# A change to a kernel

A Trainium2 kernel in Tile for eight cores. Each change is traced through the code before it is run; then its result is given, and at the end why.

## The inputs

From the reference program:

~~~python
kernel_name = 'mk_xattn_seq_d1_seqx_r4_669047'
~~~

The reference program's inputs, by name, type and shape, before any split over the cores:

~~~text
x: bfloat16 [32, 256, 320]
ctx_2048: bfloat16 [32, 120, 512]
fside_S_0: bfloat16 [256]
L0_xattn_W_q: bfloat16 [320, 320]
L0_xattn_W_k: bfloat16 [512, 320]
L0_xattn_W_v: bfloat16 [512, 320]
L0_xattn_W_k_ip: bfloat16 [512, 320]
L0_xattn_W_v_ip: bfloat16 [512, 320]
L0_xattn_W_out: bfloat16 [320, 320]
L0_xattn_b_out: bfloat16 [320]
~~~

## The kernel

This version passes the check below. Parts that the changes do not touch are left out, as marked.

~~~python
import numpy as np
import concourse.bass as bass
from concourse import mybir
from concourse.kernels.custom_comms.operand import get_peer_info
from concourse.libnrt import PhysicalAddress, logical_to_physical_core_id
AF = mybir.ActivationFunctionType
ALU = mybir.AluOpType
AX = mybir.AxisListType
BF = mybir.dt.bfloat16
F32 = mybir.dt.float32
NB, S, C, T, TX, E, H = 4, 256, 320, 120, 116, 512, 20
def input_shard_spec():
    c = ("core_a", "core_b", "hbm")
    return {"x": (c, None, None), "ctx_2048": (c, None, None)}
def _const_tables():
    p = np.arange(128)
    tab = np.zeros((128, 34), np.float32)
    for hl in range(8):
        tab[:, hl * 4 : 4 + hl * 4] = (p // 16 == hl)[:, None]
    tab[:, 32] = (p % 32) < 16
    tab[:, 33] = (p % 32) >= 16
    return tab
def kernel(tc, ins, outs):
# ... lines 24 to 29 left out
    tab_d = nc.inline_tensor(_const_tables(), name="tab")
    ET = mybir.EngineType
    LO, HI = float(2.0**-60), float(2.0**60)
    LAST = NB - 1
    with (
        tc.sbuf_pool(name="const", bufs=1) as cp,
        tc.sbuf_pool(name="pp", bufs=12) as ppool,
        tc.sbuf_pool(name="small", bufs=2) as sm,
        tc.psum_pool(name="psS", bufs=2) as psS,
        tc.psum_pool(name="psU", bufs=2) as psU,
        tc.psum_pool(name="psW", bufs=2) as psW,
    ):
        tab = cp.tile([128, 34], F32, name="tabs")
        hm = tab[:, 0:32]
        idn = cp.tile([128, 128], BF, name="idn")
        ones = cp.tile([128, 128], BF, name="ones")
        xs = cp.tile([128, 8, 384], BF, name="xs")
        ctxs = cp.tile([128, NB, E], BF, name="ctxs")
        Wq = cp.tile([128, 3, 384], BF, name="Wq")
        Wk = cp.tile([128, 4, 384], BF, name="Wk")
        Wv = cp.tile([128, 4, C], BF, name="Wv")
        Wki = cp.tile([128, 4, 384], BF, name="Wki")
        Wvi = cp.tile([128, 4, 384], BF, name="Wvi")
        Wo = cp.tile([128, 3, C], BF, name="Wo")
        Wpc = cp.tile([128, NB, C], BF, name="Wpc")
        bob = cp.tile([128, C], BF, name="bob")
        msk = cp.tile([128, 2], BF, name="msk")
        mh = cp.tile([128, 1], F32, name="mh")
        msk32 = cp.tile([128, 2], F32, name="msk32")
        xT = cp.tile([128, NB, 3, S], BF, name="xT")
        qT = cp.tile([128, NB, 3, S], BF, name="qT")
        ctxT = cp.tile([128, NB, 4, T], BF, name="ctxT")
        kE = cp.tile([128, NB, 3, TX], BF, name="kE")
        kO = cp.tile([128, NB, 3, TX], BF, name="kO")
        G = cp.tile([128, NB, T], BF, name="G")
        V = cp.tile([128, NB, H, 21], BF, name="V")
        rnip = cp.tile([128, 16], F32, name="rnip")
        ipx = cp.tile([16, E], BF, name="ipx")
        ipT = cp.tile([128, 4, 16], BF, name="ipT")
        kipb = cp.tile([128, 3, NB, 32], BF, name="kipb")
        vipb = cp.tile([128, 3, NB, 80], BF, name="vipb")
        aip = cp.tile([128, NB, 2, 80], F32, name="aip")
        comb = [cp.tile([128, 2, 512], BF, name=f"comb{i}") for i in range(2)]
        res = cp.tile([128, 8, C], BF, name="res")
        gath = cp.tile([128, NB, 7, 2 * C], BF, name="gath")
        rmx = cp.tile([128, 2, 2, H], F32, name="rmx")
        rmn = cp.tile([128, 2, 2, H], F32, name="rmn")
        good = cp.tile([128, 4 * H], BF, name="good")
        goodb = cp.tile([128, 4 * H], BF, name="goodb")
        flag = cp.tile([1, 1], F32, name="flag")
        flags = cp.tile([1, 8], F32, name="flags")
        fsum = cp.tile([1, 1], F32, name="fsum")
        fint = cp.tile([1, 1], mybir.dt.int32, name="fint")
        xsf = xs[:].rearrange("p q c -> p (q c)")[:, 0 : 8 * C]
        res2 = xsf.rearrange("p (q c) -> p q c", c=C)
        gath2 = cp.tile([128, 7, 8 * C], BF, name="gath2")
        def kview(w):
            return w[:, :].rearrange("(k p) c -> p k c", p=128)
        def load_x(b, eng):
            eng.dma_start(
                out=xs[:, 2 * b : 2 * b + 2, 0:C],
                in_=x[b].rearrange("(st p) c -> p st c", p=128),
            )
# ... lines 93 to 99 left out
        warm = cp.tile([128, 512], BF, name="warm")
# ... lines 101 to 139 left out
        for cb in comb:
# ... lines 141 to 144 left out
        def wtile(shape, dt, name):
            return psW.tile(shape, dt, name=name, tag="W")
        def utile(shape, dt, name):
            return psU.tile(shape, dt, name=name, tag="U")
        def prep_ctxT(b):
            ct = wtile([128, 4, 128], BF, "ct")
            for k in range(4):
                nc.tensor.transpose(
                    ct[:, k, 0:T], ctxs[0:T, b, k * 128 : (k + 1) * 128], idn[0:T, 0:T]
                )
            yield
            nc.scalar.copy(ctxT[:, b, :, :], ct[:, :, 0:T])
        def prep_xT(b):
            xt = wtile([128, 3, S], BF, "xt")
            for k in range(3):
                for st in range(2):
                    nc.tensor.transpose(
                        xt[:, k, st * 128 : (st + 1) * 128],
                        xs[:, 2 * b + st, k * 128 : (k + 1) * 128],
                        idn[:],
                    )
            yield
            nc.vector.tensor_copy(xT[:, b, :, :], xt[:])
        def prep_q(b, js, eng="act"):
            qp = wtile([128, 2, S], F32, "qp")
            for i, j in enumerate(js):
                for k in range(3):
                    nc.tensor.matmul(
                        qp[:, i, :],
                        lhsT=Wq[:, k, j * 128 : (j + 1) * 128],
                        rhs=xT[:, b, k, :],
                        start=k == 0,
                        stop=k == 2,
                    )
            yield
            dst = qT[:, b, js[0] : js[-1] + 1, :]
            if eng == "act":
                nc.scalar.mul(dst, qp[:, 0 : len(js), :], 0.25)
            else:
                nc.vector.tensor_scalar(dst, qp[:, 0 : len(js), :], 0.25, None, op0=ALU.mult)
        def prep_kG(b, js=(0, 1, 2), withG=True, split=False):
            kp = wtile([128, 4, 128], F32, "kp")
            n = len(js)
# ... lines 188 to 216 left out
        def prep_vc(b):
            nc.gpsimd.tensor_tensor(
                V[0:TX, b, :, 17:21],
                G[0:TX, b, TX:T].unsqueeze(1).to_broadcast([TX, H, 4]),
                rnip[0:TX, 4 * b : 4 * b + 4].unsqueeze(1).to_broadcast([TX, H, 4]),
                op=ALU.mult,
            )
            yield
        def prep_v(b):
            vp = wtile([128, 512], F32, "vp")
            for k in range(4):
                nc.tensor.matmul(
                    vp[0:TX, 0:C],
                    lhsT=ctxT[:, b, k, 0:TX],
                    rhs=Wv[:, k, :],
                    start=k == 0,
                    stop=k == 3,
                )
            yield
            nc.scalar.copy(
                V[0:TX, b, :, 0:16], vp[0:TX, 0:C].rearrange("p (h d) -> p h d", d=16)
            )
        def prep_rnip():
            junk = sm.tile([16, E], BF, name="junk", bufs=1)
            n2 = sm.tile([16, 1], F32, name="n2", bufs=1)
            nc.scalar.activation(junk[:], ipx[:], AF.Square, accum_out=n2[:])
            rn = sm.tile([16, 1], F32, name="rn", bufs=1)
            nc.vector.tensor_scalar(n2[:], n2[:], 1e-24, None, op0=ALU.max)
            nc.gpsimd.tensor_tensor(rn[:], n2[:], mh[0:16], op=ALU.pow)
            dg = sm.tile([16, 16], F32, name="dg", bufs=1)
# ... lines 247 to 249 left out
            on32 = sm.tile([16, 128], F32, name="on32", bufs=1)
# ... lines 251 to 256 left out
        def prep_ipT():
            it = wtile([128, 4, 16], BF, "it")
            for k in range(4):
                nc.tensor.transpose(
                    it[:, k, :], ipx[:, k * 128 : (k + 1) * 128], idn[0:16, 0:16]
                )
            yield
            nc.vector.tensor_copy(ipT[:], it[:])
        def prep_ip(which):
            W = (Wki, Wvi)[which]
# ... lines 267 to 277 left out
            for j in range(3):
# ... lines 279 to 295 left out
                )
        def prep_wa(b):
            wp = wtile([128, 512], F32, "wp")
            for j in range(3):
                kk = 128 if j < 2 else 64
                nc.tensor.matmul(
                    wp[0:80, 0:C],
                    lhsT=vipb[0:kk, j, b, :],
                    rhs=Wo[0:kk, j, :],
                    start=j == 0,
                    stop=j == 2,
                )
            for st in range(2):
                for j in range(3):
                    n = 32 if j < 2 else 16
                    o = C + st * 80 + j * 32
                    nc.tensor.matmul(
                        wp[:, o : o + n],
                        lhsT=qT[:, b, j, st * 128 : (st + 1) * 128],
                        rhs=kipb[:, j, b, 0:n],
                        start=True,
                        stop=True,
                    )
            yield
            nc.scalar.copy(Wpc[0:80, b, :], wp[0:80, 0:C])
            nc.scalar.copy(
                aip[:, b, :, :], wp[:, C : C + 160].rearrange("p (s f) -> p s f", s=2)
            )
        def heat(n, mk=None):
            hp = (mk or utile)([128, 512], F32, "hp")
            for _ in range(n):
                nc.tensor.matmul(
                    hp[:], lhsT=warm[:, 0:128], rhs=warm[:], start=True, stop=True
                )
        Pa, Wa, Pt, St, Sp = {}, {}, {}, {}, {}
# ... lines 331 to 345 left out
        def unit_S(b, u):
            sp = psS.tile([128, 2, 2, S], F32, name="sp", tag="S")
            if b < LAST or u == 2:
                uu = 4 if b == LAST else u
                for pr in range(2):
                    for i in range(2):
                        slot = 2 * uu + i
                        j, rg = slot // 4, 32 * (slot % 4)
                        nc.tensor.matmul(
                            sp[0:TX, i, pr, :],
                            lhsT=(kE, kO)[pr][rg : rg + 32, b, j, :],
                            rhs=qT[rg : rg + 32, b, j, :],
                            start=True,
                            stop=True,
                        )
            else:
                st, r0 = u // 3, 2 * ((u % 3) % 2)
                for jj in range(2):
                    for pr in range(2):
                        for i in range(2):
                            rg = 32 * (r0 + i)
                            nc.tensor.matmul(
                                sp[0:TX, i, jj, pr * 128 : pr * 128 + 128],
                                lhsT=(kE, kO)[pr][rg : rg + 32, b, jj, :],
                                rhs=qT[rg : rg + 32, b, jj, st * 128 : st * 128 + 128],
                                start=True,
                                stop=True,
                            )
            Sp[b, u] = sp
        def unit_exp(b, u):
            P = ppool.tile([128, 4, S], BF, name="P")
            po = P[0:TX]
            if b < LAST or u == 2:
                po = po.rearrange("p (i r) s -> p i r s", r=2)
            else:
                po = po.rearrange("p (i r) s -> p i r s", i=2)
            nc.scalar.activation(po, Sp[b, u][0:TX], AF.Exp)
            Pt[b, u] = P
            for h, st, ix in unit_heads(b, u):
                Pa[b, h, st] = P[(slice(0, TX),) + ix[1:]]
        def unit_U(b, u, heads=None):
            P = Pt[b, u]
            W = ppool.tile([128, 4, S], BF, name="W", bufs=10)
            for i in range(2):
                up = psU.tile([128, 2, S], F32, name="up", tag="U")
                nc.tensor.matmul(
                    up[0:TX],
                    lhsT=G[0:TX, b, 0:TX],
                    rhs=P[0:TX, 2 * i : 2 * i + 2, :],
                    start=True,
                    stop=True,
                )
                nc.vector.tensor_tensor(
                    W[0:TX, 2 * i : 2 * i + 2, :],
                    up[0:TX],
                    P[0:TX, 2 * i : 2 * i + 2, :],
                    op=ALU.mult,
                )
            for h, st, ix in heads or unit_heads(b, u):
                Wa[b, h, st] = W[(slice(0, TX),) + ix[1:]]
        def new_stats(b):
            for nm, sh in (("lu", [128, 2, 2, H]), ("rq", [128, 2, H]),
                           ("g", [128, 2, H, 4]), ("gm", [128, 2, H]), ("es", [128, 2, H])):
                St[b, nm] = sm.tile(sh, F32, name=nm)
        def pv_mm(b, pv, st, hs):
            for h in hs:
                nc.tensor.matmul(
                    pv[:, h * 22 : h * 22 + 21],
                    lhsT=Pa[b, h, st],
                    rhs=V[0:TX, b, h, :],
                    start=True,
                    stop=True,
                )
                nc.tensor.matmul(
                    pv[:, h * 22 + 21 : h * 22 + 22],
                    lhsT=Wa[b, h, st],
                    rhs=ones[0:TX, 0:1],
                    start=True,
                    stop=True,
                )
        def norms(b, pvv, ss, pool, later=False):
            lu, rq = St[b, "lu"], St[b, "rq"]
            rl, qm = lu[:, 0, ss, :], lu[:, 1, ss, :]
            rq = rq[:, ss, :]
            nc.vector.tensor_scalar(qm, pvv[:, :, :, 21], 1e-38, None, op0=ALU.max)
            if pool:
                nc.gpsimd.tensor_tensor(
                    rq, qm, mh[:].unsqueeze(2).to_broadcast([128, ss.stop - ss.start, H]), op=ALU.pow
                )
            else:
                nc.scalar.activation(rq, qm, AF.Ln)
                nc.scalar.activation(rq, rq, AF.Exp, scale=-0.5)
            nc.vector.reciprocal(rl, pvv[:, :, :, 16])
            def fin():
                nc.vector.scalar_tensor_tensor(
                    rq, in0=rl, scalar=1e12, in1=rq, op0=ALU.mult, op1=ALU.min
                )
            if later:
                return fin
            fin()
        def fin_pv(b, st):
            if st == 0:
                new_stats(b)
                St[b, "pvs"] = sm.tile([128, 2, 440], F32, name="pvs")
            pv = wtile([128, 512], F32, "pv")
            pv_mm(b, pv, st, range(H))
            yield
            nc.scalar.copy(St[b, "pvs"][:, st, :], pv[:, 0:440])
        def fin_st1(b, pool=False):
            norms(b, St[b, "pvs"][:].rearrange("p s (h e) -> p s h e", e=22), slice(0, 2), pool)
            check_acc(b)
            yield
        def fin_st2(b, eng):
            lu, rq, g = (St[b, nm] for nm in ("lu", "rq", "g"))
            pvv = St[b, "pvs"][:].rearrange("p s (h e) -> p s h e", e=22)
            eng.tensor_tensor(
                g[:], pvv[:, :, :, 17:21], rq[:].unsqueeze(3).to_broadcast([128, 2, H, 4]), op=ALU.mult
            )
            gf = g[:].rearrange("p s h n -> p s (h n)")
            eng.tensor_tensor(gf, gf, aip[:, b, :, :], op=ALU.add)
            for st in range(2):
                nc.gpsimd.tensor_tensor(
                    comb[b % 2][:, st, 0:C].rearrange("p (h d) -> p h d", d=16),
                    pvv[:, st, :, 0:16],
                    lu[:, 0, st, :].unsqueeze(2).to_broadcast([128, H, 16]),
                    op=ALU.mult,
                )
            yield
        def fin_ch1b(b, eng):
            g, gm = St[b, "g"], St[b, "gm"]
            nc.vector.tensor_reduce(gm[:], g[:], axis=AX.X, op=ALU.max)
            eng.tensor_tensor(
                g[:], g[:], gm[:].unsqueeze(3).to_broadcast([128, 2, H, 4]), op=ALU.subtract
            )
            yield
        def check_acc(b):
            lu = St[b, "lu"]
            nc.vector.tensor_tensor(rmx[:], rmx[:], lu[:], op=ALU.max)
            nc.vector.tensor_tensor(rmn[:], rmn[:], lu[:], op=ALU.min)
        def fin_ch1(b, eng, ss=slice(0, 2)):
            g, gm = St[b, "g"][:, ss], St[b, "gm"][:, ss]
            gf = g.rearrange("p s h n -> p s (h n)")
            eng.tensor_tensor(gf, gf, aip[:, b, ss, :], op=ALU.add)
            yield
            nc.vector.tensor_reduce(gm, g, axis=AX.X, op=ALU.max)
            eng.tensor_tensor(
                g, g, gm.unsqueeze(3).to_broadcast([128, ss.stop - ss.start, H, 4]), op=ALU.subtract
            )
        def fin_ch2(b, eng, ss=slice(0, 2), mid=None):
            n = ss.stop - ss.start
            g, es = St[b, "g"][:, ss], St[b, "es"][:, ss]
            nc.scalar.activation(g, g, AF.Exp)
            nc.vector.tensor_reduce(es, g, axis=AX.X, op=ALU.add)
            nc.vector.reciprocal(es, es)
            if mid:
                mid()
            if eng is nc.vector and n == 1:
                nc.vector.scalar_tensor_tensor(
                    comb[b % 2][:, ss, 384:464].rearrange("p s (h n) -> p s h n", n=4),
                    in0=es.unsqueeze(3).to_broadcast([128, n, H, 4]),
                    scalar=msk32[:, ss],
                    in1=g,
                    op0=ALU.mult,
                    op1=ALU.mult,
                )
                return
            eng.tensor_tensor(
                es, es, msk[:, ss].unsqueeze(2).to_broadcast([128, n, H]), op=ALU.mult
            )
            eng.tensor_tensor(
                comb[b % 2][:, ss, 384:464].rearrange("p s (h n) -> p s h n", n=4),
                g,
                es.unsqueeze(3).to_broadcast([128, n, H, 4]),
                op=ALU.mult,
            )
            yield
        def fin_tp(b, act=False):
            cb = comb[b % 2]
            tp = wtile([128, 2, 4, 128], BF, "tp")
            for st in range(2):
                for k in range(3):
                    nc.tensor.transpose(
                        tp[:, st, k, :], cb[:, st, k * 128 : (k + 1) * 128], idn[:]
                    )
                nc.tensor.transpose(tp[:, st, 3, :], cb[:, st, 384:512], idn[:])
            yield
            ts = sm.tile([128, 2, 4, 128], BF, name="ts")
            (nc.scalar.copy if act else nc.vector.tensor_copy)(ts[:], tp[:])
            St[b, "tsA"] = ts[:, :, 0:3, :]
            St[b, "tsB"] = ts[:, :, 3, :]
        def fin_tpA(b, sts=(0, 1), act=False, mk=None):
            cb = comb[b % 2]
            tp = (mk or wtile)([128, 2, 3, 128], BF, "tpA")
            for st in sts:
                for k in range(3):
                    nc.tensor.transpose(
                        tp[:, st, k, :], cb[:, st, k * 128 : (k + 1) * 128], idn[:]
                    )
            yield
            if (b, "tsA") not in St or len(sts) == 2:
                St[b, "tsA"] = sm.tile([128, 2, 3, 128], BF, name="tsA", bufs=1)
            ts = St[b, "tsA"]
            ss = slice(sts[0], sts[-1] + 1)
            (nc.scalar.copy if act else nc.vector.tensor_copy)(ts[:, ss], tp[:, ss])
        def fin_tpB(b, sts=(0, 1), act=False, mk=None):
            cb = comb[b % 2]
            tp = (mk or wtile)([128, 2, 128], BF, "tpB")
            for st in sts:
                nc.tensor.transpose(tp[0:81, st, :], cb[:, st, 384:465], idn[:])
            yield
            if (b, "tsB") not in St or len(sts) == 2:
                St[b, "tsB"] = sm.tile([128, 2, 128], BF, name="tsB", bufs=1)
            ts = St[b, "tsB"]
            ss = slice(sts[0], sts[-1] + 1)
            (nc.scalar.copy if act else nc.vector.tensor_copy)(ts[0:81, ss], tp[0:81, ss])
        def fp_res(b, st, fp):
            for k in range(3):
                n = min(128, C - k * 128)
                nc.tensor.matmul(
                    fp[:, k * 128 : k * 128 + n],
                    lhsT=xT[:, b, k, st * 128 : (st + 1) * 128],
                    rhs=idn[:, 0:n],
                    start=k == 0,
                    stop=False,
                )
        def fp_text(b, st, fp, first=False):
            for k in range(3):
                kk = 128 if k < 2 else 64
                nc.tensor.matmul(
                    fp[:, 0:C],
                    lhsT=St[b, "tsA"][0:kk, st, k, :],
                    rhs=Wo[0:kk, k, :],
                    start=first and k == 0,
                    stop=False,
                )
        def fp_ip(b, st, fp):
            nc.tensor.matmul(
                fp[:, 0:C],
                lhsT=St[b, "tsB"][0:81, st, :],
                rhs=Wpc[0:81, b, :],
                start=False,
                stop=True,
            )
        def fin_fp(b, st):
            fp = wtile([128, 512], F32, "fp")
            pool = b < LAST
            if not pool:
                fp_res(b, st, fp)
            fp_text(b, st, fp, pool)
            fp_ip(b, st, fp)
            yield
            if pool:
                fpc = sm.tile([128, C], F32, name="fpc", bufs=1)
                nc.scalar.copy(fpc[:], fp[:, 0:C])
                nc.gpsimd.tensor_tensor(
                    res[:, 2 * b + st, :], fpc[:], xs[:, 2 * b + st, 0:C], op=ALU.add
                )
            else:
                nc.scalar.copy(res[:, 2 * b + st, :], fp[:, 0:C])
        def fin_fpx(b, st):
            fp = wtile([128, 512], F32, "fp")
            fp_res(b, st, fp)
            fp_text(b, st, fp)
            fp_ip(b, st, fp)
            yield
            nc.scalar.copy(res2[:, 2 * b + st, :], fp[:, 0:C])
        groups = [list(range(8))]
        def phys_of(arm, r):
            lg = arm.logical - arm.logical % 8 + r
            ph = logical_to_physical_core_id(lg, arm.node_id_4, trn_type="TRN2")
            return PhysicalAddress.from_phys(ph, node_id=arm.node_id_4)
        def exchange(cc, sem, slots, mine, store):
            for arm in tc.SwitchCoreId([ET.Pool, ET.SP], n=128):
                rank = arm.logical % 8
                root = phys_of(arm, 0)
                if rank == 0:
                    total = 0
                    for r in range(1, 8):
                        src = phys_of(arm, r)
                        total += bin(get_peer_info(src, root).peer_dma_mask).count("1")
                    cc.wait_entry_barrier(synchronizes=[slots])
                    cc.wait_inc(sem, total, acquire=[slots])
                    store()
                else:
# ... lines 630 to 637 left out
                    )
        def send(cc, b, sts=(0, 1), sem=None):
            ss = slice(sts[0], sts[-1] + 1)
            cs = slice(sts[0] * C, (sts[-1] + 1) * C)
            mine = res[:, 2 * b + sts[0] : 2 * b + sts[-1] + 1, :]
            def store():
                ob = out.rearrange("(r b) (st p) c -> b p r st c", b=NB, p=128)[b]
                nc.sync.dma_start(out=ob[:, 0, ss], in_=mine)
                if len(sts) == 1:
                    nc.sync.dma_start(out=ob[:, 1:8, sts[0], :], in_=gath[:, b, :, cs])
                else:
                    for r in range(1, 8):
                        nc.sync.dma_start(
                            out=ob[:, r, ss],
                            in_=gath[:, b, r - 1, cs].rearrange("p (st c) -> p st c", c=C),
                        )
            exchange(
                cc,
                cc.sems[b] if sem is None else cc.sems[sem],
                gath[:, b, :, cs],
                mine.rearrange("p s c -> p (s c)"),
                store,
            )
            yield
        def check_send(cc):
            nc.vector.tensor_scalar(
                goodb[:], rmx[:].rearrange("p a s h -> p (a s h)"), HI, None, op0=ALU.is_le
            )
            nc.vector.scalar_tensor_tensor(
                good[:],
                in0=rmn[:].rearrange("p a s h -> p (a s h)"),
                scalar=LO,
                in1=goodb[:],
                op0=ALU.is_ge,
                op1=ALU.mult,
            )
            cq = wtile([128, 512], F32, "cq")
            nc.tensor.matmul(
                cq[0:1, 0 : 4 * H], lhsT=ones[:, 0:1], rhs=good[:], start=True, stop=True
            )
            nc.vector.tensor_reduce(flag[:], cq[0:1, 0 : 4 * H], axis=AX.X, op=ALU.add)
            cc.remote_dma_broadcast_einops(
                flags[:], flag[:], remote_sem=cc.sems[NB], repeat="R p f -> S p (R f)"
            )
        def check_recv(cc):
            cc.wait_inc(cc.sems[NB], 16, acquire=[flags[:]])
            nc.vector.tensor_reduce(fsum[:], flags[:], axis=AX.X, op=ALU.add)
            nc.vector.tensor_copy(fint[:], fsum[:])
        def run(t):
            for _ in t:
                pass
        def exact_P(b, u):
            P = ppool.tile([128, 4, S], BF, name="P")
            for st in range(2):
                sl = slice(st * 128, (st + 1) * 128)
                sp = psS.tile([128, 2, 512], F32, name="spx", tag="S")
                for i in range(2):
                    slot = 2 * u + i
                    j, rg = slot // 4, 32 * (slot % 4)
                    for pr in range(2):
                        nc.tensor.matmul(
                            sp[:, i, pr * TX : (pr + 1) * TX],
                            lhsT=qT[rg : rg + 32, b, j, sl],
                            rhs=(kE, kO)[pr][rg : rg + 32, b, j, :],
                            start=True,
                            stop=True,
                        )
                spv = sp[:, :, 0 : 2 * TX].rearrange("p i (r t) -> p i r t", t=TX)
                nm = sm.tile([128, 2, 2], F32, name="nm")
                nc.vector.tensor_reduce(nm[:], spv, axis=AX.X, op=ALU.max)
                nc.vector.tensor_scalar(nm[:], nm[:], -1.0, None, op0=ALU.mult)
                Px = sm.tile([128, 4, TX], BF, name="Px")
                for i in range(2):
                    for r in range(2):
                        nc.scalar.activation(
                            Px[:, 2 * i + r, :], spv[:, i, r, :], AF.Exp, bias=nm[:, i, r : r + 1]
                        )
                pt = wtile([128, 4, 128], BF, "pt")
                for h in range(4):
                    nc.tensor.transpose(pt[0:TX, h, :], Px[:, h, :], idn[:])
                nc.vector.tensor_copy(P[0:TX, :, sl], pt[0:TX])
            Pt[b, u] = P
            heads = [
                (4 * u + h, st, (slice(None), h, slice(st * 128, st * 128 + 128)))
                for h in range(4)
                for st in range(2)
            ]
            for h, st, ix in heads:
                Pa[b, h, st] = P[(slice(0, TX),) + ix[1:]]
            unit_U(b, u, heads)
        def exact_path(cc):
            for b in range(NB):
                for u in range(5):
                    exact_P(b, u)
                for t in (
                    fin_pv(b, 0),
                    fin_pv(b, 1),
                    fin_st1(b, True),
                    fin_st2(b, nc.gpsimd),
                    fin_ch1b(b, nc.gpsimd),
                    fin_ch2(b, nc.gpsimd),
                    fin_tpA(b),
                    fin_tpB(b),
                    fin_fpx(b, 0),
                    fin_fpx(b, 1),
                ):
                    run(t)
            def store():
                ob = out.rearrange("(r b) (st p) c -> p r (b st) c", b=NB, p=128)
                nc.sync.dma_start(out=ob[:, 0], in_=res2)
                for r in range(1, 8):
                    nc.sync.dma_start(
                        out=ob[:, r],
                        in_=gath2[:, r - 1, :].rearrange("p (q c) -> p q c", c=C),
                    )
            exchange(
                cc,
                cc.sems[NB + 1],
                gath2[:],
                xsf,
                store,
            )
        ev, held = {}, []
        def add(t, *slots):
            for n, ph in slots:
                ev.setdefault((n, ph), []).append(t)
        def warmup(n):
            while len(held) >= 2:
                run(held.pop(0))
            heat(n, wtile)
        hot = {}
        def phase(n, ph):
            for t in ev.get((n, ph), []):
                if ph == "C":
                    if n in hot:
                        warmup(hot[n])
                    while len(held) >= 2:
                        run(held.pop(0))
                    held.append(t)
                next(t, None)
                if ph != "C" and t in held and t.gi_frame is None:
                    held.remove(t)
        def pe(t, n, *more):
            add(t, (n, "C"), (n + 1, "A"), *more)
        add(prep_rnip(), (1, "B"), (3, "C"), (4, "A"))
        pe(prep_v(0), 1)
        pe(prep_ipT(), 1)
        add(prep_vc(0), (4, "B"))
        for b in range(1, NB):
            n0 = 5 * (b - 1)
            pe(prep_ctxT(b), max(n0 - 1, 0))
            pe(prep_xT(b), n0)
            pe(prep_kG(b), n0 + 1)
            pe(prep_q(b, (0, 1)), n0 + 2)
            if b == 1:
                pe(prep_ip(0), 2)
                pe(prep_ip(1), 3)
            add(prep_vc(b), (n0 + 6, "B"))
            pe(prep_v(b), n0 + 3)
            pe(prep_q(b, (2,)), n0 + 4)
            pe(prep_wa(b - 1), n0 + 4)
        pe(prep_wa(LAST), 5 * NB - 6)
        with tc.collective(
            replica_groups=groups, shared_outs=[gath[:], gath2[:], flags[:]], sems=NB + 3
        ) as cc:
            for b in range(LAST):
                n0 = 5 * (b + 1)
                fast = b == LAST - 1
                eng = nc.gpsimd
                pe(fin_pv(b, 0), n0)
                m = n0 + (0 if fast else 1)
                pe(fin_pv(b, 1), m)
                add(fin_st1(b), (m + 1, "B"))
                if fast:
                    add(fin_st2(b, nc.vector), (m + 2, "B"))
                    add(fin_ch1b(b, nc.vector), (m + 2, "B"))
                    add(fin_ch2(b, nc.gpsimd), (m + 3, "A"))
                    t = fin_tp(b, True)
                    add(t, (m + 3, "C"), (m + 4, "A"))
                    pe(fin_fp(b, 0), m + 4)
                else:
                    add(fin_st2(b, eng), (m + 2, "A"))
                    m += 3
                    add(fin_ch1b(b, eng), (m, "B"))
                    m += 1
                    add(fin_ch2(b, eng), (m, "B"))
                    m += 1
                    pe(fin_tp(b), m)
                    pe(fin_fp(b, 0), m + 1)
                    m += 1 if b == LAST - 2 else 2
                    pe(fin_fp(b, 1), m)
                    add(send(cc, b), (m + 1, "B"))
            with tc.manual_schedule(engines={ET.PE, ET.Activation, ET.DVE}):
                U = [(n // 5, n % 5) for n in range(5 * NB)]
                heat(7)
                run(prep_ctxT(0))
                run(prep_xT(0))
                heat(1)
                run(prep_kG(0, (0,), True, True))
                run(prep_q(0, (0,), "dve"))
                heat(1)
                unit_S(*U[0])
                unit_S(*U[1])
                unit_exp(*U[0])
                run(prep_kG(0, (1, 2), False))
                run(prep_q(0, (1, 2), "dve"))
                s0, s1 = slice(0, 1), slice(1, 2)
                def uh(u, st):
                    return [h for h, t, _ in unit_heads(LAST, u) if t == st]
                def vw(pv):
                    return pv[:, 0:440].rearrange("p (s h e) -> p s h e", s=1, e=22)
                def bc(t, n):
                    return t.unsqueeze(3).to_broadcast([128, 1, H, n])
                def cbv(ss):
                    return comb[LAST % 2][:, ss, 0:C].rearrange("p s (h d) -> p s h d", d=16)
                def ops(ss, pvv, ve, ge):
                    st = ss.start
                    sd = St[LAST, "lu"], St[LAST, "rq"][:, ss, :], St[LAST, "g"][:, ss]
                    lu, rq, g = sd
                    rl, qm = lu[:, 0, ss, :], lu[:, 1, ss, :]
                    gm, es = St[LAST, "gm"][:, ss], St[LAST, "es"][:, ss]
                    gf = g.rearrange("p s h n -> p s (h n)")
                    o = {}
                    o["qm"] = lambda: nc.vector.tensor_scalar(
                        qm, pvv[:, :, :, 21], 1e-38, None, op0=ALU.max
                    )
                    o["ln"] = lambda: nc.scalar.activation(rq, qm, AF.Ln)
                    o["rs"] = lambda: nc.scalar.activation(rq, rq, AF.Exp, scale=-0.5)
                    o["rl"] = lambda: nc.vector.reciprocal(rl, pvv[:, :, :, 16])
                    o["mn"] = lambda: nc.vector.scalar_tensor_tensor(
                        rq, in0=rl, scalar=1e12, in1=rq, op0=ALU.mult, op1=ALU.min
                    )
                    o["cv"] = lambda: ve.tensor_tensor(
                        cbv(ss), pvv[:, :, :, 0:16], bc(rl, 16), op=ALU.mult
                    )
                    o["g"] = lambda: ge.tensor_tensor(g, pvv[:, :, :, 17:21], bc(rq, 4), op=ALU.mult)
                    o["add"] = lambda: ge.tensor_tensor(gf, gf, aip[:, LAST, ss, :], op=ALU.add)
                    o["max"] = lambda: nc.vector.tensor_reduce(gm, g, axis=AX.X, op=ALU.max)
                    o["sub"] = lambda: nc.vector.tensor_tensor(g, g, bc(gm, 4), op=ALU.subtract)
                    o["exp"] = lambda: nc.scalar.activation(g, g, AF.Exp)
                    o["sum"] = lambda: nc.vector.tensor_reduce(es, g, axis=AX.X, op=ALU.add)
                    o["rec"] = lambda: nc.vector.reciprocal(es, es)
                    o["pip"] = lambda: nc.vector.scalar_tensor_tensor(
                        comb[LAST % 2][:, ss, 384:464].rearrange("p s (h n) -> p s h n", n=4),
                        in0=bc(es, 4),
                        scalar=msk32[:, st : st + 1],
                        in1=g,
                        op0=ALU.mult,
                        op1=ALU.mult,
                    )
                    def go(names):
                        for nm in names.split():
                            o[nm]()
                    return go
                pv30 = pv31 = None
                for n in range(5 * NB):
                    phase(n, "A")
                    if n == 5 * NB - 1:
                        pvs0 = sm.tile([128, 2, 440], F32, name="pvs")
                        nc.scalar.copy(pvs0[:, 0, :], pv30[:, 0:440])
                        d0 = ops(s0, vw(pvs0[:, 0, :]), nc.gpsimd, nc.gpsimd)
                        d0("qm ln rs rl mn g add cv")
                    else:
                        unit_exp(*U[n + 1])
                    unit_U(*U[n])
                    if n + 2 < 5 * NB:
                        unit_S(*U[n + 2])
                    phase(n, "B")
                    if n == 5 * NB - 2:
                        new_stats(LAST)
                        while len(held) >= 2:
                            run(held.pop(0))
                        pv30 = wtile([128, 512], F32, "pv30")
                        pv_mm(LAST, pv30, 0, range(H))
                    phase(n, "C")
                    if n == 5 * NB - 1:
                        pv31 = psS.tile([128, 2, 512], F32, name="pv31", tag="S")
                        for u in (2, 3):
                            pv_mm(LAST, pv31[:, 0, :], 1, uh(u, 1))
                fp31 = psS.tile([128, 2, 512], F32, name="fp31", tag="S")
                d1 = ops(s1, vw(pv31[:, 0, :]), nc.vector, nc.vector)
                d0("max sub exp")
                pv_mm(LAST, pv31[:, 0, :], 1, uh(4, 1))
                phase(5 * NB, "A")
                tA0 = fin_tpA(LAST, (0,), True, utile)
                next(tA0)
                fp30 = wtile([128, 512], F32, "fp30")
                fp_res(LAST, 0, fp30)
                fp_res(LAST, 1, fp31[:, 0, :])
                fp21 = fin_fp(LAST - 1, 1)
                next(fp21)
                d1("qm ln rs rl cv mn g")
                d0("sum")
                d1("add")
                d0("rec")
                d1("max")
                d0("pip")
                d1("sub")
                run(tA0)
                d1("exp")
                tA1 = fin_tpA(LAST, (1,), True, utile)
                next(tA1)
                run(tA1)
                run(fp21)
                run(send(cc, LAST - 1))
                tB0 = fin_tpB(LAST, (0,), True, utile)
                next(tB0)
                run(tB0)
                fp_text(LAST, 1, fp31[:, 0, :])
                fp_text(LAST, 0, fp30)
                fp_ip(LAST, 0, fp30)
                nc.scalar.copy(res[:, 2 * LAST, :], fp30[:, 0:C])
                run(send(cc, LAST, (0,)))
                d1("sum rec pip")
                check_acc(LAST)
                tB1 = fin_tpB(LAST, (1,), False, utile)
                next(tB1)
                run(tB1)
                fp_ip(LAST, 1, fp31[:, 0, :])
                nc.scalar.copy(res[:, 2 * LAST + 1, 0:160], fp31[:, 0, 0:160])
                nc.vector.tensor_copy(res[:, 2 * LAST + 1, 160:C], fp31[:, 0, 160:C])
                check_send(cc)
                run(send(cc, LAST, (1,), NB + 2))
            check_recv(cc)
            v = nc.values_load(fint[0:1, 0:1])
            with tc.If(v < 8 * 128 * 4 * H):
                exact_path(cc)
~~~

## The check

Each version is built for the chip and then run in the instruction-level simulator with its race detector on. The run must end, and the outputs must be finite and agree with the reference within bounds. A version can fail by a data race, a semaphore race, a deadlock, NaN or inf, wrong values, a read of memory that it has not written, or a refusal by the build. The simulator fills memory that was never written with NaN and refuses most reads of bytes that still belong to an earlier tile. Tile gives a tile its slot at its first write; tiles of one tag take their slots in the order in which the code first writes them, while other ready work may be reordered; a deadlock over slots is found when the kernel is built.

## Change 1, to the kernel above

~~~diff
--- before.py
+++ after.py
@@ -33,7 +33,7 @@
     LAST = NB - 1
     with (
         tc.sbuf_pool(name="const", bufs=1) as cp,
-        tc.sbuf_pool(name="pp", bufs=12) as ppool,
+        tc.sbuf_pool(name="pp", bufs=10) as ppool,
         tc.sbuf_pool(name="small", bufs=2) as sm,
         tc.psum_pool(name="psS", bufs=2) as psS,
         tc.psum_pool(name="psU", bufs=2) as psU,
@@ -385,7 +385,7 @@
                 Pa[b, h, st] = P[(slice(0, TX),) + ix[1:]]
         def unit_U(b, u, heads=None):
             P = Pt[b, u]
-            W = ppool.tile([128, 4, S], BF, name="W", bufs=10)
+            W = ppool.tile([128, 4, S], BF, name="W", bufs=9)
             for i in range(2):
                 up = psU.tile([128, 2, S], F32, name="up", tag="U")
                 nc.tensor.matmul(
@@ -407,17 +407,18 @@
             for nm, sh in (("lu", [128, 2, 2, H]), ("rq", [128, 2, H]),
                            ("g", [128, 2, H, 4]), ("gm", [128, 2, H]), ("es", [128, 2, H])):
                 St[b, nm] = sm.tile(sh, F32, name=nm)
-        def pv_mm(b, pv, st, hs):
+        def pv_mm(b, pv, st, hs, off=0):
             for h in hs:
+                o = h * 22 + off
                 nc.tensor.matmul(
-                    pv[:, h * 22 : h * 22 + 21],
+                    pv[:, o : o + 21],
                     lhsT=Pa[b, h, st],
                     rhs=V[0:TX, b, h, :],
                     start=True,
                     stop=True,
                 )
                 nc.tensor.matmul(
-                    pv[:, h * 22 + 21 : h * 22 + 22],
+                    pv[:, o + 21 : o + 22],
                     lhsT=Wa[b, h, st],
                     rhs=ones[0:TX, 0:1],
                     start=True,
@@ -451,6 +452,20 @@
             pv_mm(b, pv, st, range(H))
             yield
             nc.scalar.copy(St[b, "pvs"][:, st, :], pv[:, 0:440])
+        def fin_pvc(b, h0, h1, sts=(0, 1)):
+            if h0 == 0:
+                new_stats(b)
+                St[b, "pvs"] = sm.tile([128, 2, 440], F32, name="pvs")
+            nh = h1 - h0
+            pv = wtile([128, 512], F32, "pv")
+            for i, st in enumerate(sts):
+                pv_mm(b, pv, st, range(h0, h1), (i * nh - h0) * 22)
+            yield
+            ss = slice(sts[0], sts[-1] + 1)
+            nc.scalar.copy(
+                St[b, "pvs"][:, ss, h0 * 22 : h1 * 22],
+                pv[:, 0 : len(sts) * nh * 22].rearrange("p (s f) -> p s f", s=len(sts)),
+            )
         def fin_st1(b, pool=False):
             norms(b, St[b, "pvs"][:].rearrange("p s (h e) -> p s h e", e=22), slice(0, 2), pool)
             check_acc(b)
@@ -533,6 +548,15 @@
             (nc.scalar.copy if act else nc.vector.tensor_copy)(ts[:], tp[:])
             St[b, "tsA"] = ts[:, :, 0:3, :]
             St[b, "tsB"] = ts[:, :, 3, :]
+        def fin_tph(b, st, act=False, mk=None):
+            cb = comb[b % 2]
+            tp = (mk or wtile)([128, 4, 128], BF, "tph")
+            for k in range(4):
+                nc.tensor.transpose(tp[:, k, :], cb[:, st, k * 128 : (k + 1) * 128], idn[:])
+            yield
+            ts = sm.tile([128, 4, 128], BF, name="tsh")
+            (nc.scalar.copy if act else nc.vector.tensor_copy)(ts[:], tp[:])
+            St[b, "ts", st] = ts
         def fin_tpA(b, sts=(0, 1), act=False, mk=None):
             cb = comb[b % 2]
             tp = (mk or wtile)([128, 2, 3, 128], BF, "tpA")
@@ -573,7 +597,11 @@
                 kk = 128 if k < 2 else 64
                 nc.tensor.matmul(
                     fp[:, 0:C],
-                    lhsT=St[b, "tsA"][0:kk, st, k, :],
+                    lhsT=(
+                        St[b, "ts", st][0:kk, k, :]
+                        if (b, "ts", st) in St
+                        else St[b, "tsA"][0:kk, st, k, :]
+                    ),
                     rhs=Wo[0:kk, k, :],
                     start=first and k == 0,
                     stop=False,
@@ -581,14 +609,18 @@
         def fp_ip(b, st, fp):
             nc.tensor.matmul(
                 fp[:, 0:C],
-                lhsT=St[b, "tsB"][0:81, st, :],
+                lhsT=(
+                    St[b, "ts", st][0:81, 3, :]
+                    if (b, "ts", st) in St
+                    else St[b, "tsB"][0:81, st, :]
+                ),
                 rhs=Wpc[0:81, b, :],
                 start=False,
                 stop=True,
             )
         def fin_fp(b, st):
             fp = wtile([128, 512], F32, "fp")
-            pool = b < LAST
+            pool = b < LAST - 1
             if not pool:
                 fp_res(b, st, fp)
             fp_text(b, st, fp, pool)
@@ -659,7 +691,7 @@
                 store,
             )
             yield
-        def check_send(cc):
+        def check_mm():
             nc.vector.tensor_scalar(
                 goodb[:], rmx[:].rearrange("p a s h -> p (a s h)"), HI, None, op0=ALU.is_le
             )
@@ -675,6 +707,9 @@
             nc.tensor.matmul(
                 cq[0:1, 0 : 4 * H], lhsT=ones[:, 0:1], rhs=good[:], start=True, stop=True
             )
+            St["cq"] = cq
+        def check_send(cc):
+            cq = St["cq"]
             nc.vector.tensor_reduce(flag[:], cq[0:1, 0 : 4 * H], axis=AX.X, op=ALU.add)
             cc.remote_dma_broadcast_einops(
                 flags[:], flag[:], remote_sem=cc.sems[NB], repeat="R p f -> S p (R f)"
@@ -726,6 +761,9 @@
                 Pa[b, h, st] = P[(slice(0, TX),) + ix[1:]]
             unit_U(b, u, heads)
         def exact_path(cc):
+            for b in (LAST - 1, LAST):
+                for st in range(2):
+                    St.pop((b, "ts", st), None)
             for b in range(NB):
                 for u in range(5):
                     exact_P(b, u)
@@ -795,38 +833,38 @@
             add(prep_vc(b), (n0 + 6, "B"))
             pe(prep_v(b), n0 + 3)
             pe(prep_q(b, (2,)), n0 + 4)
-            pe(prep_wa(b - 1), n0 + 4)
-        pe(prep_wa(LAST), 5 * NB - 6)
+        for b, n in enumerate((7, 12, 15, 16)):
+            pe(prep_wa(b), n)
         with tc.collective(
             replica_groups=groups, shared_outs=[gath[:], gath2[:], flags[:]], sems=NB + 3
         ) as cc:
-            for b in range(LAST):
-                n0 = 5 * (b + 1)
+            pe(fin_pvc(LAST, 0, 16, (0,)), 17)
+            pe(fin_pvc(LAST, 16, 20, (0,)), 18)
+            for b, (p0, p1, q1, q2, q3, q4, q5, tp, f0, f1) in enumerate(
+                (
+                    (5, 6, (7, "B"), (8, "A"), (9, "B"), (9, "B"), (10, "B"), 11, 14, 15),
+                    (8, 10, (11, "B"), (12, "A"), (13, "B"), (13, "B"), (14, "B"), 16, 17, 17),
+                    (13, 15, (16, "B"), (17, "B"), (17, "B"), (18, "A"), None, 18, 19, 19),
+                )
+            ):
                 fast = b == LAST - 1
-                eng = nc.gpsimd
-                pe(fin_pv(b, 0), n0)
-                m = n0 + (0 if fast else 1)
-                pe(fin_pv(b, 1), m)
-                add(fin_st1(b), (m + 1, "B"))
+                eng = nc.vector if fast else nc.gpsimd
+                pe(fin_pvc(b, 0, 10), p0)
+                pe(fin_pvc(b, 10, 20), p1)
+                add(fin_st1(b), q1)
+                add(fin_st2(b, eng), q2)
+                add(fin_ch1b(b, eng), q3)
+                add(fin_ch2(b, nc.gpsimd), q4 if fast else q5)
                 if fast:
-                    add(fin_st2(b, nc.vector), (m + 2, "B"))
-                    add(fin_ch1b(b, nc.vector), (m + 2, "B"))
-                    add(fin_ch2(b, nc.gpsimd), (m + 3, "A"))
-                    t = fin_tp(b, True)
-                    add(t, (m + 3, "C"), (m + 4, "A"))
-                    pe(fin_fp(b, 0), m + 4)
+                    pe(fin_tph(b, 0, True), tp)
+                    pe(fin_tph(b, 1), tp)
+                    pe(fin_fp(b, 0), f0)
+                    pe(fin_fp(b, 1), f1)
                 else:
-                    add(fin_st2(b, eng), (m + 2, "A"))
-                    m += 3
-                    add(fin_ch1b(b, eng), (m, "B"))
-                    m += 1
-                    add(fin_ch2(b, eng), (m, "B"))
-                    m += 1
-                    pe(fin_tp(b), m)
-                    pe(fin_fp(b, 0), m + 1)
-                    m += 1 if b == LAST - 2 else 2
-                    pe(fin_fp(b, 1), m)
-                    add(send(cc, b), (m + 1, "B"))
+                    pe(fin_tp(b), tp)
+                    pe(fin_fp(b, 0), f0)
+                    pe(fin_fp(b, 1), f1)
+                    add(send(cc, b), (f1 + 1, "B"))
             with tc.manual_schedule(engines={ET.PE, ET.Activation, ET.DVE}):
                 U = [(n // 5, n % 5) for n in range(5 * NB)]
                 heat(7)
@@ -889,13 +927,11 @@
                         for nm in names.split():
                             o[nm]()
                     return go
-                pv30 = pv31 = None
+                pv31 = None
                 for n in range(5 * NB):
                     phase(n, "A")
                     if n == 5 * NB - 1:
-                        pvs0 = sm.tile([128, 2, 440], F32, name="pvs")
-                        nc.scalar.copy(pvs0[:, 0, :], pv30[:, 0:440])
-                        d0 = ops(s0, vw(pvs0[:, 0, :]), nc.gpsimd, nc.gpsimd)
+                        d0 = ops(s0, vw(St[LAST, "pvs"][:, 0, :]), nc.gpsimd, nc.gpsimd)
                         d0("qm ln rs rl mn g add cv")
                     else:
                         unit_exp(*U[n + 1])
@@ -903,59 +939,42 @@
                     if n + 2 < 5 * NB:
                         unit_S(*U[n + 2])
                     phase(n, "B")
-                    if n == 5 * NB - 2:
-                        new_stats(LAST)
-                        while len(held) >= 2:
-                            run(held.pop(0))
-                        pv30 = wtile([128, 512], F32, "pv30")
-                        pv_mm(LAST, pv30, 0, range(H))
                     phase(n, "C")
                     if n == 5 * NB - 1:
                         pv31 = psS.tile([128, 2, 512], F32, name="pv31", tag="S")
                         for u in (2, 3):
                             pv_mm(LAST, pv31[:, 0, :], 1, uh(u, 1))
-                fp31 = psS.tile([128, 2, 512], F32, name="fp31", tag="S")
                 d1 = ops(s1, vw(pv31[:, 0, :]), nc.vector, nc.vector)
                 d0("max sub exp")
+                phase(5 * NB, "A")
+                run(send(cc, LAST - 1))
                 pv_mm(LAST, pv31[:, 0, :], 1, uh(4, 1))
-                phase(5 * NB, "A")
-                tA0 = fin_tpA(LAST, (0,), True, utile)
-                next(tA0)
+                fp31 = psS.tile([128, 2, 512], F32, name="fp31", tag="S")
                 fp30 = wtile([128, 512], F32, "fp30")
+                fp_res(LAST, 1, fp31[:, 0, :])
                 fp_res(LAST, 0, fp30)
-                fp_res(LAST, 1, fp31[:, 0, :])
-                fp21 = fin_fp(LAST - 1, 1)
-                next(fp21)
-                d1("qm ln rs rl cv mn g")
-                d0("sum")
-                d1("add")
-                d0("rec")
-                d1("max")
-                d0("pip")
-                d1("sub")
-                run(tA0)
-                d1("exp")
+                d0("sum rec pip")
+                t0 = fin_tph(LAST, 0, True, utile)
+                next(t0)
+                d1("qm ln rs rl cv mn g add")
+                run(t0)
+                fp_text(LAST, 0, fp30)
+                fp_ip(LAST, 0, fp30)
+                d1("max sub exp")
                 tA1 = fin_tpA(LAST, (1,), True, utile)
                 next(tA1)
                 run(tA1)
-                run(fp21)
-                run(send(cc, LAST - 1))
-                tB0 = fin_tpB(LAST, (0,), True, utile)
-                next(tB0)
-                run(tB0)
-                fp_text(LAST, 1, fp31[:, 0, :])
-                fp_text(LAST, 0, fp30)
-                fp_ip(LAST, 0, fp30)
                 nc.scalar.copy(res[:, 2 * LAST, :], fp30[:, 0:C])
                 run(send(cc, LAST, (0,)))
+                fp_text(LAST, 1, fp31[:, 0, :])
+                check_acc(LAST)
                 d1("sum rec pip")
-                check_acc(LAST)
                 tB1 = fin_tpB(LAST, (1,), False, utile)
                 next(tB1)
                 run(tB1)
+                check_mm()
                 fp_ip(LAST, 1, fp31[:, 0, :])
-                nc.scalar.copy(res[:, 2 * LAST + 1, 0:160], fp31[:, 0, 0:160])
-                nc.vector.tensor_copy(res[:, 2 * LAST + 1, 160:C], fp31[:, 0, 160:C])
+                nc.scalar.copy(res[:, 2 * LAST + 1, :], fp31[:, 0, 0:C])
                 check_send(cc)
                 run(send(cc, LAST, (1,), NB + 2))
             check_recv(cc)
~~~

### Trace

1. Hunks in order.
 - `ppool` bufs 12 → 10 (tag P) and `W` bufs 10 → 9.
 - `pv_mm` gains `off`, shifting PSUM columns.
 - New `fin_pvc`: a head range of one or two st per `pv` tile (tag W), copied to `St[b,"pvs"]`.
 - New `fin_tph`: per-st transpose to a new SBUF tag `tsh`. `fp_text` and `fp_ip` choose it when `(b,"ts",st)` exists.
 - `fin_fp`: `pool = b < LAST - 1`.
 - `check_send` is split into `check_mm` (tile `cq`, tag W) and the send.
 - `exact_path` pops the `"ts"` keys.
 - `prep_wa(b)` moves to 7, 12, 15, 16.
 - A new table of phases for batches 0 to 2. The pv work for LAST st 0 goes to phases 17 and 18.
 - The tail is reordered: `pv30`, `fp21`, `tA0`, `tB0` disappear, `t0` appears, and the last `res` copy is one ACT copy.

2. Do 10 slots of P suffice? Step n writes P(n+1), which takes the slot of P(n-9).
 - n=9 needs P(0), read last by the pv matmuls of batch 0 (phases 5 and 6).
 - n=14 needs P(5), last read at 8C. n=16 needs P(7), which holds heads 8 to 11 and is last read at 10C. n=18 needs P(9), read at 10C.
 - All releases are earlier in program order.
 - W: step n takes the slot of W(n-9). n=9 needs W(0) (5C), n=16 needs W(7) (10C), n=19 needs W(10) (13C). This closes on those phases.

3. Are the P and W views written before `fin_pvc` reads them?
 - Heads 0..9 are units 0 to 2 of a batch. Batch 1 at 8C needs units 5, 6, 7, and `unit_U` has reached 8. The second half at 10C needs up to unit 9.
 - Batch 2 at 13C needs 10 to 12, at 15C up to 14.
 - For LAST, `unit_S` puts st 0 in units 0 and 1 (heads 0 to 15) and heads 16 to 19 in unit 2. Phase 17C follows `unit_U` of units 15 and 16, and 18C follows unit 17. The exact mapping of `unit_heads` is left out, but it must match the layout in `unit_S`.

4. Column arithmetic of `fin_pvc(b,10,20)`: nh=10, i=0 gives off=-220, so h=10 starts at 0. i=1 gives off=0, so h=10 starts at 220 and h=19 ends at 440. The copy reads 0:440 as (s=2, f=220) into `pvs[:, 0:2, 220:440]`. For (16,20,(0,)): off=-352, columns 0:88 go to 352:440. Each column is written once, in one bank. These shapes agree.

5. Slots of psW with three C tasks at phase 18: `fin_pvc(LAST,16,20)`, `fin_tph(2,0)`, `fin_tph(2,1)`. Before the third, `while len(held) >= 2: run(held.pop(0))` finishes the pvs copy and frees a slot. No cycle arises.

6. V for the new pv phases: `prep_vc(b)` at (n0+6,"B") gives 6, 11 and 16 for b=1, 2, 3; pv starts at 8, 13, 17. `prep_v(3)` finishes at 14A. All precede.

7. `prep_wa` moved, and it is the writer printed for `aip[:, b]` and `Wpc[0:80, b]`. The copy stands after its `yield`: `nc.scalar.copy(aip[:, b, :, :], ...)`. `pe` places the matmuls at (n,"C") and the copy at (n+1,"A"), unless `held` drains it earlier, which still cannot precede (n,"C").
 - b=0: n=7, copy by 8A. b=1: n=12, copy by 13A. b=2: n=15, copy by 16A. b=3: n=16, copy by 17A.
 - The reader is in `fin_st2`, before its yield: `eng.tensor_tensor(gf, gf, aip[:, b, :, :], op=ALU.add)`.
 - b=0: q2=(8,"A"). Both are in the list for (8,"A"), and `prep_wa(0)` was added first, so write precedes read.
 - b=2: q2=(17,"B"), after 16A. LAST: the first read is in `d0` at n=19, after 17A.
 - b=1: the tuple is `(8, 10, (11, "B"), (12, "A"), ...)`, so `fin_st2(1)` runs at (12,"A").

8. Does something run `prep_wa(1)` before (12,"A")? The loop does `phase(n, "A")` first and `phase(n, "C")` last in a step. At 12A the generator of `prep_wa(1)` has not been started: its first `next` is at 12C, so not even the matmuls into `wp` exist. It is not in `held` either, because only a "C" visit appends it.
 - Tile derives dependencies from the trace order, so the Pool add is a reader ahead of the ACT write. The later copy merely waits on it as a write after read. Nothing can turn it into a read of the new values.
 - In the old code `prep_wa(1)` ran at 9C/10A and `fin_st2(1)` at (13,"A"), so the order was right before.

9. What do the bytes of `aip[:, 1]` hold at that add? `aip` is a `cp` tile with one buffer, and the printed writers are `prep_wa(b)` only, each writing its own b. Slice b=1 is untouched by `prep_wa(0)`. Lines 101 to 139 are left out; an initial fill there is not printed, and a zero fill would only turn the fault into missing logits for batch 1. As printed, the add reads 128 × 2 × 80 floats that were never written. The simulator's fill is NaN.

10. Remaining places.
 - `tsh` has two slots and three tiles; the third, `(LAST,0)`, reuses the slot of (2,0), whose readers are the 19C matmuls, earlier than `run(t0)`.
 - pvs(3) reuses pvs(1), last read by `fin_st2(1)`; the stats of batch 1 end at 14B.
 - `fp_text(LAST,1,...)` finds no `"ts"` key for st 1 and uses `tsA` from `tA1`, written for st 1.
 - `check_mm` takes a psW slot beside `fp30`; the batch 2 tiles close at (20,"A"). `rmx` is up to date, since `check_acc(LAST)` follows `d1("qm ln rs rl ...")`.
 - Space: P and W give back 3 × 2048 bytes, `tsh` takes 2 × 1024.

11. Weighing: no slot cycle, layout fault or semaphore change was found in the printed lines. The one fault is certain on every schedule: `fin_st2(1)` at (12,"A") reads `aip[:, 1]` before its writer at 12C/13A. The forecast is a read of memory never written.

Verdict before the run: it reads memory that it has not written, or goes out of bounds (chance of passing: 4 in 100).

### Result

The version read memory that it had not written, or went out of bounds.

~~~text
concourse.bass_interp.WorkerFailure: Worker process crashed during simulation: 1 (exit code 1), 2 (exit code 1), 3 (exit code 1), 4 (exit code 1), 5 (exit code 1), 6 (exit code 1), 7 (exit code 1), 8 (exit code 1)
Worker 1 raised RuntimeError: Attempt to read data for sbuf tensor aip_140 (id: 33) accessed memory that's uninitialized
(The other workers' errors are in this exception's `raised`, and on stderr.)
~~~

## Trying a fix

Steps 7 to 9 found it: the message's `aip_140` is `aip`, whose slice for batch 1 `fin_st2(1)` reads at (12,"A"), before `prep_wa(1)` starts at 12C. Phase 11 puts its copy ahead of the add in 12A's list; the other batches already have that order.

~~~diff
--- before.py
+++ after.py
@@ -834,5 +834,5 @@
             pe(prep_v(b), n0 + 3)
             pe(prep_q(b, (2,)), n0 + 4)
-        for b, n in enumerate((7, 12, 15, 16)):
+        for b, n in enumerate((7, 11, 15, 16)):
             pe(prep_wa(b), n)
         with tc.collective(
~~~

`prep_wa(1)` is registered before `fin_st2(1)`, so its copy is traced first at 12A. Its queries are ready after phase 5. Phase 11C now holds `prep_kG(3)`, `prep_wa(1)` and `fin_tp(0)`; the `held` loop drains the oldest before the third takes a W slot, so two slots suffice. No space is added. A fault hidden in the reordered tail is the remaining risk. Chance of passing: 87 in 100.

The patched version passed the check.

The pass confirms that the copy ahead of the add in 12A's list closes the fault, and that no second one was hidden behind it in the simulator; nothing was run on a chip. The patch cures the fault. It gives up only the change's phase 12 for `prep_wa(1)`, one step of its spacing. The pass does not prove the tail or the smaller slot counts each on its own.

## Why change 1 failed

Tile takes dependencies from the order in which accesses are traced, so a copy traced after the add can only wait for it and never supply its value. Before the change, the copy fell at 10A and the add at 13A, and that order had the slice written before it was read. On a chip (not run) the add would take whatever SBUF held, giving wrong values in `g` for batch 1, so a run would be harmed.

The trace in hindsight. The forecast was right, and by the real cause. Steps 7 and 8 decided it. Step 2 has a slip: "P(0), read last by the pv matmuls of batch 0 (phases 5 and 6)"; heads 0 to 3 lie in `fin_pvc(b, 0, 10)`, so the last such read is at 5C. The conclusion there is unaffected. Step 9's doubt about lines 101 to 139 is settled: no fill there covers all of the bytes that were read. Step 3 and the head numbers in step 2 leaned on the left-out `unit_heads`; the patched version's pass supports them in the simulator.

To carry over. When generators are moved between numbered phases, compare for every batch the phase and list position of the write (here a copy after a `yield`) with those of each reader that needs its value; here one table entry put a read at 12A ahead of a write at 13A.
